# A change to a kernel

A Trainium2 kernel in raw Bass. Each change is traced through the code before it is run; then its result is given, and at the end why.

## The inputs

From the reference program:

~~~python
kernel_name = 'mk_gnn_ffn_d2_gnn_r8_93c998'
~~~

The reference program's inputs, by name, type and shape:

~~~text
x: float32 [6250, 256]
src: int32 [100000]
dst: int32 [100000]
L0_gnn_W: float32 [8, 256, 32]
L0_gnn_bW: float32 [8, 32]
L0_gnn_a_src: float32 [8, 32]
L0_gnn_a_dst: float32 [8, 32]
L0_gnn_a_bias: float32 [8]
L0_ffn_Wg: float32 [256, 8]
L0_ffn_bg: float32 [8]
L0_ffn_W1: float32 [8, 256, 512]
L0_ffn_b1: float32 [8, 512]
L0_ffn_W2: float32 [8, 512, 256]
L0_ffn_b2: float32 [8, 256]
L1_gnn_W: float32 [8, 256, 32]
L1_gnn_a: float32 [8, 160]
L1_ffn_W_fx: float32 [256, 512]
L1_ffn_b_fx: float32 [512]
L1_ffn_W_x: float32 [256, 512]
L1_ffn_b_x: float32 [512]
L1_ffn_W_slice: float32 [64, 64]
L1_ffn_b_slice: float32 [64]
L1_ffn_W_q: float32 [64, 64]
L1_ffn_W_k: float32 [64, 64]
L1_ffn_W_v: float32 [64, 64]
L1_ffn_W_out: float32 [512, 256]
L1_ffn_b_out: float32 [256]
L1_ffn_temperature: float32 [1, 8, 1, 1]
~~~

## The kernel

This version passes the check below. Parts that the changes do not touch are left out, as marked.

~~~python
from contextlib import ExitStack
import concourse.bass as bass
from concourse import mybir
ALU = mybir.AluOpType
ACT = mybir.ActivationFunctionType
AX = mybir.AxisListType
F32 = mybir.dt.float32
BF16 = mybir.dt.bfloat16
I32 = mybir.dt.int32
U32 = mybir.dt.uint32
P = 128
N, F = 6250, 256
H, DH = 8, 32
E = 100000
FC = F // P
NT = -(-N // P)
TAIL = N - (NT - 1) * P
LANES, COLS = 125, 800
assert LANES * COLS == E
RING = 8
ET = -(-((E + NT * (P - 1)) // P) // RING) * RING
GW = F + H
# ... lines 23 to 26 left out
CODE = 8
# ... lines 28 to 33 left out
SG, SD = 64, 64
INNER = H * SD
STOP = 99
class Pack:
# ... lines 38 to 41 left out
    def sb(self, name, shape, dt=F32):
        return self.stack.enter_context(self.nc.sbuf_tensor(name, shape, dt))
    def ps(self, name, shape, dt=F32):
        return self.stack.enter_context(self.nc.psum_tensor(name, shape, dt))
    def sem(self, name):
        s = Pack.layer[1].enter_context(self.nc.semaphore(name))
        Pack.layer[0].append(s)
        return s
    def pool_dma_sem(self, name):
        return Pack.whole.enter_context(self.nc.semaphore(name))
class Link:
    def __init__(self, eng, sem):
        self.eng, self.sem, self.n = eng, sem, 0
# ... lines 55 to 64 left out
        def _(pool):
            for s in sems:
                pool.sem_clear(s)
    stack.close()
    Pack.layer = ([], stack)
def constants(nc, top):
    c = {}
    c["ident"] = top.sb("ident", [P, P])
    c["negid"] = top.sb("negid", [P, P])
    c["sel"] = top.sb("sel", [KC, H, P], BF16)
    c["slot"] = top.sb("slot_row", [P, P])
# ... lines 76 to 97 left out
def triangles(nc, m, c):
    c["before"] = m.sb("before", [P, P])
    c["upto"] = m.sb("upto", [P, P])
    cleared = m.sem("triangles_cleared")
    with nc.Block() as block:
        @block.gpsimd
        def _(pool):
            pool.memset(c["before"][:, :], 0.0).then_inc(cleared, 1)
            pool.memset(c["upto"][:, :], 0.0).then_inc(cleared, 1)
            pool.wait_ge(cleared, 2)
            for name, cmp in (("before", ALU.is_ge), ("upto", ALU.is_gt)):
                pool.affine_select(out=c[name][:, :], in_=c[name][:, :], compare_op=cmp, fill=1.0,
                                   base=0, pattern=[[-1, P]], channel_multiplier=1)
def selectors(nc, c):
    with ExitStack() as st:
        m = Pack(nc, st)
        node = m.sb("node_no", [P, CODE], I32)
# ... lines 115 to 119 left out
        numbered, link_sem, made, turned = (m.sem(n) for n in ("nodes_numbered", "sel_link", "sel_made",
# ... lines 121 to 123 left out
            def _(pool):
                pool.iota(node[:, :], pattern=[[0, CODE]], base=0, channel_multiplier=1)\
                    .then_inc(numbered, 1)
# ... lines 127 to 152 left out
            def _(pe):
                pe.wait_ge(made, 1)
                for h in range(H):
                    mm = pe.transpose(banks[h // 4][0:KC, h % 4 * P:(h % 4 + 1) * P], col[:, h, :],
                                      c["ident"][:, :])
                mm.then_inc(turned, 1)
# ... lines 159 to 166 left out
        self.link = top.sem(f"order_link{tag}")
# ... lines 168 to 173 left out
        self.scattered = [top.pool_dma_sem(f"scattered{tag}{h}") for h in range(2)]
# ... lines 175 to 206 left out
    link = Link(dve, o.link)
# ... lines 208 to 263 left out
    link(dve.scalar_tensor_tensor(out=o.addr[:, :], in0=b["hi"][:, :], scalar=float(ET),
                                  in1=b["run"][:, :], op0=ALU.mult, op1=ALU.add))
# ... lines 266 to 278 left out
        mm = pe.matmul(b[bank][0:1, 0:half], c["ones"][0:NT - 1, 0:1],
                       b["ge"][0:NT - 1, h * half:(h + 1) * half], start=True, stop=True)
# ... lines 281 to 305 left out
def sort_buffers(nc, stack, tag, o):
# ... lines 307 to 309 left out
    made = m.sem(f"pads_made{tag}")
    with nc.Block() as block:
        @block.vector
        def _(dve):
            dve.memset(pads[:, :, 0].bitcast(F32), float(2 * P + P)).then_inc(made, 1)
            dve.memset(pads[:, :, 1], N).then_inc(made, 1)
        @block.gpsimd
        def _(pool):
            pool.iota(b["tcount"][:, :], pattern=[[1, ET]], base=0, channel_multiplier=0,
                      allow_small_or_imprecise_dtypes=True)
        @block.sync
        def _(sp):
            sp.wait_ge(made, 2)
            order_loads(sp, o, pads[:, :, :])
            sp.wait_ge(o.loaded, 32)
            sp.wait_ge(o.padded, 16)
# ... lines 326 to 331 left out
            def _(dve):
                order_vector(dve, o, b, c, tid_row)
            @block.tensor
            def _(pe):
                order_tensor(pe, o, b, c)
def norm_stats(nc, top, tag, x, mv, rstd, save=None):
    with ExitStack() as st:
# ... lines 339 to 342 left out
        saved = m.sem(f"x_saved{tag}")
        did, var_ready, rooted = (m.sem(f"norm_{n}{tag}") for n in ("stat_done", "var_ready", "rooted"))
        with nc.Block() as block:
# ... lines 346 to 358 left out
            def _(act):
                act.wait_ge(var_ready, 2)
                act.activation(root[:, :], mv[:, :, 1], ACT.Sqrt, bias=eps[:, 0:1]).then_inc(rooted, 1)
            @block.sync
            def _(sp):
                if save is not None:
                    sp.dma_start(node_dram(save), x[:, :, :]).then_inc(saved, 16)
                    sp.wait_ge(saved, 16)
# ... lines 367 to 378 left out
def project(nc, tag, c, x, mv, rstd, wcat, brow, width, evacuate, extra=None):
    with ExitStack() as st:
# ... lines 381 to 388 left out
        s = {n: m.sem(f"proj_{n}{tag}") for n in names}
        with nc.Block() as block:
            @block.vector
            def _(dve):
                def body(t, k):
                    dve.wait_ge(s["xn_free"], t + 1)
                    dve.tensor_scalar(xn[:, k, :], tile_of(x, t), col_of(mv[:, :, 0], t),
                                      col_of(rstd, t), ALU.subtract, ALU.mult).then_inc(s["xn_ready"], 1)
                pairs(dve, NT, body)
                if extra:
                    extra["vector"](dve)
            @block.scalar
            def _(act):
                def turned(t, k):
                    act.wait_ge(s["turned"], t + 1)
                    act.activation(xt[:, k, :, :], tps[k], ACT.Copy).then_inc(s["xt_ready"], 1)
# ... lines 405 to 415 left out
            def _(pe):
                pe.sem_inc(s["xn_free"], 2)
                def turn(t, k):
# ... lines 419 to 450 left out
            @block.gpsimd
            def _(pool):
                if extra:
                    extra["gpsimd"](pool, s["rows_ready"])
# ... lines 455 to 467 stand in the diff
        lg_t = m.sb(f"lg_t{tag}", [KC, 2, P], BF16)
        tmax = m.sb(f"tmax{tag}", [P, 2, H])
        drop = m.sb(f"drop{tag}", [P, 2, 2, H])
        scale = m.sb(f"scale{tag}", [P, 4, H])
# ... lines 472 to 484 stand in the diff
        arrived = [m.pool_dma_sem(f"arrived{tag}{i}") for i in range(R)]
        lo = lst[:, :, 0].bitcast(F32)
        class At:
            def __init__(self, it, k, lag, ids=None):
                j = k - lag
                self.slot = j % R
                self.t = it * R + j
                self.first = isinstance(it, int) and self.t == 0
                self.live = not isinstance(it, int) or 0 <= self.t < ET
                self.round = it + j // R
                if ids is not None and self.live:
# ... lines 496 to 508 stand in the diff
                ids = node_tiles(eng, engine, it) if engine is not None else None
                for k in range(n):
                    body(it, k, ids)
# ... lines 512 to 518 stand in the diff
                    a = At(it, k, lag, ids)
                    if a.live and stage is not None:
                        stage(a)
            return body
        def node(table, a):
            return table[:, bass.ds(a.tid, 1), :].rearrange("p a b -> p (a b)")
        with nc.Block() as block:
            @block.sync
            def _(sp):
                sp.dma_start(lst[:, :, :], order.sorted.rearrange("(p t) c -> p t c", p=P))\
                    .then_inc(s["list_in"], 16)
            @block.gpsimd
            def _(pool):
# ... lines 532 to 539 left out
                def encode(it, h):
                    half = slice(h * W, (h + 1) * W)
                    pool.wait_ge(s["bits_in"], it * 2 + (h + 1))
                    pool.sem_inc(s["passed"], 1)
                    pool.tensor_copy(lg[:, half, H:KC - 1], bits[:, half, :]).then_inc(s["coded"], 1)
                def gather(k):
                    pool.indirect_dma_start(
                        got[:, k, :], None, table,
                        bass.IndirectOffsetOnAxis(ap=idx[:, k // W, k % W:k % W + 1], axis=0),
                    ).then_inc(arrived[k], 16)
                def weigh(a):
                    q = a.slot % 4
                    pool.wait_ge(s["ex_in"], a.n)
                    pool.tensor_tensor(wv[:, q, :, 0:DH],
# ... lines 554 to 559 stand in the diff
                    if k % W == 0:
                        for j in range(W):
                            pool.wait_ge(arrived[k + j], it * 16)
                            pool.sem_inc(s["passed"], 1)
                        stage(it, k // W)
                    gather(k)
                    if k == 0:
                        encode(it - 1, 1)
                    if k == W:
                        encode(it, 0)
                stage(0, 0)
                stage(0, 1)
# ... lines 572 to 589 stand in the diff
                dve.memset(mrun[:, :, :], -3e38).then_inc(s["cleared"], 1)
                dve.memset(lg[:, :, KC - 1], 1.0).then_inc(s["cleared"], 1)
                dve.wait_ge(s["cleared"], 3)
                dve.wait_ge(s["list_in"], 16)
                def select(a):
                    if a.slot % (R // 2) == 0:
                        half = slice(a.slot, a.slot + R // 2)
                        cols = slice(a.t, a.t + R // 2) if isinstance(a.t, int) else bass.ds(a.t, R // 2)
                        if not isinstance(a.t, int) or a.t >= R:
                            dve.wait_ge(s["coded"], a.round * 2 + (a.slot // (R // 2) - 1))
                        dve.tensor_tensor(bits[:, half, :],
                                          lst[:, cols, 0:1].to_broadcast([P, R // 2, CODE]),
                                          c["bits"][:, :, :].to_broadcast([P, R // 2, CODE]),
                                          ALU.bitwise_and).then_inc(s["bits_in"], 1)
                    if not isinstance(a.t, int) or a.t >= R:
                        dve.wait_ge(s["sums"], a.t + (1 - R))
                    dve.tensor_scalar(hot[:, a.slot, :], c["slot"][:, :], col_of(lo, a.t), None,
# ... lines 607 to 616 stand in the diff
                                      ALU.max).then_inc(s["leaked"], 1)
                def maximum(a):
                    k = a.slot % 2
# ... lines 620 to 625 stand in the diff
                        .then_inc(s["rise_in"], 1)
                    dve.tensor_tensor(run, run, tmax[:, k, :], ALU.max).then_inc(s["mrun_in"], 1)
                def fade(a):
                    dve.wait_ge(s["scaled"], a.n)
                    if not a.first:
                        dve.wait_ge(s["added"], a.t)
                    dve.tensor_tensor(sums_of(a), sums_of(a),
                                      scale[:, a.slot % 4, :].unsqueeze(2).to_broadcast([P, H, VW]),
                                      ALU.mult).then_inc(s["faded"], 1)
                def add(a):
                    dve.wait_ge(s["sums"], a.n)
                    dve.wait_ge(s["faded"], a.n)
                    dve.tensor_tensor(sums_of(a), sums_of(a),
                                      p_sum[:, 0:H * VW].rearrange("p (h d) -> p h d", h=H),
# ... lines 640 to 653 stand in the diff
                    act.wait_ge(s["differed"], a.n)
                    act.activation(d, d, ACT.Abs).then_inc(s["absed"], 1)
                def slope(a):
# ... lines 657 to 671 stand in the diff
                    act.wait_ge(s["ramped"], a.n)
                    act.activation(scale[:, a.slot % 4, :], drop[:, k, 1, :], ACT.Exp, scale=-1.0)\
                        .then_inc(s["scaled"], 1)
                def weights(a):
# ... lines 676 to 684 stand in the diff
                def turn(a):
                    pe.wait_ge(s["selected"], a.n)
                    if not a.first:
                        pe.wait_ge(s["copied"], a.t)
                    pe.transpose(p_turn[:, 0:P], hot[:, a.slot, :], c["ident"][:, :])\
                        .then_inc(s["turned"], 1)
                def sums(a):
                    pe.wait_ge(s["weighted"], a.n)
                    if not a.first:
                        pe.wait_ge(s["added"], a.t)
                    pe.matmul(p_sum[:, 0:H * VW], hot[:, a.slot, :],
# ... lines 696 to 730 stand in the diff
                    pe.wait_ge(s["coded"], a.round * 2 + (1 + a.slot // (R // 2)))
                    if not a.first:
                        pe.wait_ge(s["lgt_in"], a.t)
                    pe.transpose(p_lgt[0:KC, 0:P], lg[:, a.slot, :], c["ident"][:, :])\
                        .then_inc(s["lgt"], 1)
                def offsets(a):
                    if not a.first:
# ... lines 738 to 744 stand in the diff
                        pe.wait_ge(s["tmax_in"], a.t)
                    pe.wait_ge(s["lgt_in"], a.n)
                    for h in range(H):
# ... lines 748 to 755 stand in the diff
    with ExitStack() as st:
        m = Pack(nc, st)
        den = m.sb(f"den{tag}", [P, NT * H])
        ls = m.sem(f"divide_link{tag}")
        back = m.sem(f"back{tag}")
        rows = acc[:, :, :, :].rearrange("p t h d -> p (t h) d")
        with nc.Block() as block:
            @block.sync
            def _(sp):
                if reload is not None:
                    sp.dma_start(x[:, :, :], reload).then_inc(back, 16)
            @block.vector
            def _(dve):
                link = Link(dve, ls)
                link(dve.tensor_scalar(den[:, :], rows[:, :, DH], EPS_S, None, ALU.add))
                link(dve.reciprocal(den[:, :], den[:, :]))
                link(dve.tensor_tensor(rows[:, :, 0:DH], rows[:, :, 0:DH],
                                       den[:, :].unsqueeze(2).to_broadcast([P, NT * H, DH]), ALU.mult))
                if reload is not None:
                    dve.wait_ge(back, 16)
                flat = x[:, :, :].rearrange("p t (h d) -> p (t h) d", h=H)
                link(dve.tensor_tensor(flat, flat, rows[:, :, 0:DH], ALU.add))
def routed_ffn(nc, tag, c, x, mv, rstd, I, scatter):
    TG = 4
    with ExitStack() as st:
# ... lines 781 to 801 left out
        py = [m.ps(f"p_y{i}", [P, 512]) for i in range(2)]
        names = ("w_in", "xn_ready", "turned", "xt_ready", "gated", "gate_link", "masked",
                 "mask_turned", "mask_in", "hid", "gelued", "y", "taken", "hold")
        s = {n: m.sem(f"ffn_{n}{tag}") for n in names}
# ... lines 806 to 811 left out
        with nc.Block() as block:
# ... lines 813 to 826 left out
            def _(pool):
                scatter(pool)
# ... lines 829 to 839 left out
                    def link(ins):
                        n[0] += 1
                        ins.then_inc(s["gate_link"], 1)
                        dve.wait_ge(s["gate_link"], g * GL + n[0])
                        dve.sem_inc(s["hold"], 1)
# ... lines 845 to 873 left out
            def _(act):
                act.sem_inc(s["gelued"], 2)
                act.wait_ge(s["w_in"], loaded)
                def group(g, nt):
                    w = nt * P
                    for f in range(FC):
                        act.wait_ge(s["turned"], g * FC + f + 1)
                        act.activation(xt[:, f, 0:w], tp[f][:, 0:w], ACT.Copy).then_inc(s["xt_ready"], 1)
                    for e in range(XP):
# ... lines 883 to 887 left out
                        if e == 0:
                            act.wait_ge(s["mask_turned"], g + 1)
                            act.activation(mt[:, 0:w], pm[0:XP, 0:w], ACT.Copy).then_inc(s["mask_in"], 1)
                groups(act, group)
            @block.tensor
            def _(pe):
# ... lines 894 to 941 left out
                    for e in range(1, XP):
                        if e + 1 < XP:
                            up(e + 1)
                        down(e)
# ... lines 946 to 958 stand in the diff
                for f in range(FC):
                    sp.dma_start(wcat[:, f, 0:F].rearrange("p (h d) -> p h d", h=H),
# ... lines 961 to 984 stand in the diff
                                               AX.X, ALU.add))
    return wcat, a45
def slice_weights(nc, m, c, I):
    w = {}
# ... lines 989 to 995 left out
    with ExitStack() as st:
# ... lines 997 to 1006 left out
        ld, ls, turned, copied, made = (k.sem(n) for n in ("w2_loaded", "w2_link", "wx_turned",
                                                          "wx_copied", "wlog_made"))
        with nc.Block() as block:
            @block.sync
            def _(sp):
                feat = lambda n: I[n].rearrange("(f p) n -> p f n", p=P)
                row = lambda n: I[n].rearrange("(a n) -> a n", a=1)
                sp.dma_start(wx[:, :, :], feat("L1_ffn_W_x")).then_inc(ld, 16)
                sp.dma_start(w["fx"][:, :, :], feat("L1_ffn_W_fx")).then_inc(ld, 16)
                sp.dma_start(w["bfx"][:, :], row("L1_ffn_b_fx")).then_inc(ld, 16)
                sp.dma_start(w["bout"][:, :], row("L1_ffn_b_out")).then_inc(ld, 16)
                sp.dma_start(bs[:, :], row("L1_ffn_b_slice")).then_inc(ld, 16)
                sp.dma_start(ws[:, :], I["L1_ffn_W_slice"]).then_inc(ld, 16)
                sp.dma_start(bx[:, :], I["L1_ffn_b_x"].rearrange("(h d) -> d h", d=SD),
                             allow_slow_non_contiguous=True).then_inc(ld, 16)
                for i, n in enumerate(("W_q", "W_k", "W_v")):
                    sp.dma_start(w["qkv"][:, i, :], I[f"L1_ffn_{n}"]).then_inc(ld, 16)
                sp.dma_start(w["out"][:, :, :], I["L1_ffn_W_out"].rearrange("(h d) n -> d h n", d=SD)).then_inc(ld, 16)
                sp.dma_start(rt[:, :], I["L1_ffn_temperature"].rearrange("a h b c -> (a h b c)")
                             .partition_broadcast(P)).then_inc(ld, 16)
            @block.tensor
            def _(pe):
                pe.wait_ge(ld, 16 * 12)
# ... lines 1030 to 1044 left out
                mm.then_inc(made, 1)
            @block.scalar
            def _(act):
                for h in range(H):
                    act.wait_ge(turned, h + 1)
                    act.activation(wxt[:, h, :], pt[h % 2][0:SD, 0:F], ACT.Copy).then_inc(copied, 1)
            @block.vector
            def _(dve):
                link = Link(dve, ls)
                dve.wait_ge(ld, 16 * 12)
                link(dve.tensor_scalar(rt[:, :], rt[:, :], 0.1, 5.0, ALU.max, ALU.min))
                link(dve.reciprocal(rt[:, :], rt[:, :]))
                dve.wait_ge(made, 1)
                heads = lambda r: r.rearrange("p (h g) -> p h g", h=H)
# ... lines 1059 to 1068 left out
        mo = m.sb("mixed", [P, H // 2, F])
# ... lines 1070 to 1076 left out
def slice_sums(nc, c, x, mv, rstd, w, sw, sx, nrm):
    with ExitStack() as st:
# ... lines 1079 to 1091 left out
        s = {n: m.sem(f"ss_{n}") for n in names}
        heads = lambda r: r.rearrange("p (h g) -> p h g", h=H)
        wide = lambda r: r.unsqueeze(2).to_broadcast([P, H, SG])
        with nc.Block() as block:
            @block.vector
            def _(dve):
                def normal(t, k):
                    dve.wait_ge(s["added"], t + 1)
                    dve.tensor_scalar(xn[:, k, :], tile_of(x, t), col_of(mv[:, :, 0], t),
                                      col_of(rstd, t), ALU.subtract, ALU.mult).then_inc(s["xn_ready"], 1)
                def body(t, k):
                    normal(t, k)
                    dve.wait_ge(s["logit"], t + 1)
                    dve.tensor_reduce(mx[:, k, :], heads(pl[k][:, :]), AX.X, ALU.max).then_inc(s["max_in"], 1)
                    dve.wait_ge(s["max_in"], t + 1)
                    dve.tensor_tensor(heads(ex[:, k, :]), heads(pl[k][:, :]), wide(mx[:, k, :]),
                                      ALU.subtract).then_inc(s["shifted"], 1)
                    dve.wait_ge(s["exp_in"], t + 1)
                    dve.tensor_reduce(sm[:, k, :], heads(ex[:, k, :]), AX.X, ALU.add).then_inc(s["sum_in"], 1)
# ... lines 1111 to 1121 left out
            def _(act):
                def body(t, k):
                    act.wait_ge(s["turned"], t + 1)
                    act.activation(xt[:, k, :, :].rearrange("p f n -> p (f n)"), tp[:, 0:F],
                                   ACT.Copy).then_inc(s["xt_ready"], 1)
                    act.wait_ge(s["shifted"], t + 1)
                    act.activation(ex[:, k, :], ex[:, k, :], ACT.Exp).then_inc(s["exp_in"], 1)
                pairs(act, NT, body)
            @block.tensor
            def _(pe):
# ... lines 1132 to 1135 left out
                def body(t, k):
                    last = isinstance(t, int)
                    rows = TAIL if last else P
# ... lines 1139 to 1150 left out
                    mine = tile_of(sw, t)[0:rows, :]
# ... lines 1152 to 1159 left out
def slice_mix(nc, c, w, sx, nrm, mo):
    with ExitStack() as st:
# ... lines 1162 to 1166 left out
        at = m.sb("att", [SG, INNER])
# ... lines 1168 to 1173 left out
        heads = lambda r: r.rearrange("p (h g) -> p h g", h=H)
# ... lines 1175 to 1207 left out
            def _(act):
                act.wait_ge(dl, 9)
                act.activation(at[:, :], at[:, :], ACT.Exp, scale=scale).then_inc(mv_, 1)
            @block.sync
            def _(sp):
                sp.wait_ge(dl, 18)
                sp.wait_ge(mv_, 1)
                sp.dma_start(mo[SG:P, :, :], mh[:, :, :]).then_inc(mv_, 16)
                sp.wait_ge(mv_, 17)
# ... lines 1217 to 1255 left out
def slice_back(nc, c, x, w, sw, mo, out):
    C = INNER // P
    with ExitStack() as st:
# ... lines 1259 to 1264 left out
        s = {n: m.sem(f"sb_{n}") for n in names}
        with nc.Block() as block:
# ... lines 1267 to 1284 left out
            def _(pool):
                pool.sem_inc(s["turned"], 2)
                def body(t, k):
                    pool.wait_ge(s["turned"], t + 1)
                    pool.sem_inc(s["hold"], 1)
                    pool.tensor_copy(here[:, k, :], tile_of(sw, t)).then_inc(s["here_in"], 1)
                pairs(pool, NT, body)
            @block.scalar
            def _(act):
                act.sem_inc(s["wt_in"], 2)
                def body(t, k):
                    act.wait_ge(s["turned"], t + 3)
                    act.activation(wt[:, k, :, :].rearrange("p q n -> p (q n)"), tp[k][:, :],
                                   ACT.Copy).then_inc(s["wt_in"], 1)
                pairs(act, NT, body)
            @block.vector
            def _(dve):
                dve.sem_inc(s["taken"], 2)
                def body(t, k):
                    dve.wait_ge(s["out_ready"], t + 1)
                    dve.tensor_tensor(tile_of(x, t), tile_of(x, t), po[k][:, 0:F], ALU.add)\
                        .then_inc(s["taken"], 1)
                pairs(dve, NT, body)
            @block.sync
            def _(sp):
                step = (NT - 1) // 4
                for i in range(4):
                    sp.wait_ge(s["taken"], (i + 1) * step + 2)
                    sp.dma_start(node_dram(out[i * step * P:(i + 1) * step * P, :]),
                                 x[:, i * step:(i + 1) * step, :]).then_inc(s["stored"], 16)
                sp.wait_ge(s["taken"], NT + 2)
                sp.dma_start(out[(NT - 1) * P:N, :], x[0:TAIL, NT - 1, :]).then_inc(s["stored"], 16)
                sp.wait_ge(s["stored"], 80)
def node_dram(a):
    return a.rearrange("(t p) w -> p t w", p=P)
def attention_weights(nc, top, m, c, W, bW, a_src, a_dst, a_bias, x_in, x, o):
# ... lines 1321 to 1325 left out
    ld, xl, cl, ls = m.sem("w0_loaded"), top.sem("x_loaded"), m.sem("x_cleared"), m.sem("w0_link")
    with nc.Block() as block:
        @block.sync
        def _(sp):
            for f in range(FC):
                sp.dma_start(wcat[:, f, 0:F].rearrange("p (h d) -> p h d", h=H),
                             W[:, f * P:(f + 1) * P, :].rearrange("h p d -> p h d")).then_inc(ld, 16)
            sp.dma_start(brow[:, 0:F], bW.rearrange("(a h) d -> a (h d)", a=1)).then_inc(ld, 16)
            sp.dma_start(asrc[:, :], a_src.rearrange("h d -> (h d)").partition_broadcast(P)).then_inc(ld, 16)
            sp.dma_start(adst[:, :], a_dst.rearrange("h d -> (h d)").partition_broadcast(P)).then_inc(ld, 16)
            sp.dma_start(ab[:, :], a_bias.rearrange("(a h) -> a h", a=1)).then_inc(ld, 16)
            sp.wait_ge(cl, 1)
            sp.dma_start(x[:, 0:NT - 1, :], node_dram(x_in[0:(NT - 1) * P, :])).then_inc(xl, 16)
            sp.dma_start(x[0:TAIL, NT - 1, :], x_in[(NT - 1) * P:N, :]).then_inc(xl, 16)
            sp.wait_ge(xl, 32)
        @block.vector
        def _(dve):
            link = Link(dve, ls)
            dve.memset(x[:, NT - 1, :], 0.0).then_inc(cl, 1)
            dve.wait_ge(ld, 96)
            for vec, at in ((asrc, F), (adst, F + H)):
                for f in range(FC):
                    link(dve.tensor_tensor(tmp[:, :], wcat[:, f, 0:F], vec[:, :], ALU.mult))
                    link(dve.tensor_reduce(wcat[:, f, at:at + H],
                                           tmp[:, :].rearrange("p (h d) -> p h d", h=H), AX.X, ALU.add))
                link(dve.tensor_tensor(tmp[0:1, :], brow[0:1, 0:F], vec[0:1, :], ALU.mult))
                link(dve.tensor_reduce(brow[0:1, at:at + H],
                                       tmp[0:1, :].rearrange("p (h d) -> p h d", h=H), AX.X, ALU.add))
# ... lines 1354 to 1371 stand in the diff
        with nc.Block() as block:
            @block.vector
            def _(dve):
                link = Link(dve, sem)
                part = lambda i: key8[:, :, i * H:(i + 1) * H]
                link(dve.tensor_copy(part(0), near8[:, :, :]))
                link(dve.tensor_tensor(rest[:, :, :], near8[:, :, :], part(0), ALU.subtract))
                link(dve.tensor_copy(part(1), rest[:, :, :]))
                link(dve.tensor_tensor(rest[:, :, :], rest[:, :, :], part(1), ALU.subtract))
                link(dve.tensor_copy(part(2), rest[:, :, :]))
# ... lines 1382 to 1397 left out
def build(nc, I, out):
    with ExitStack() as whole:
        Pack.whole = whole
        Pack.layer = ([], whole.enter_context(ExitStack()))
# ... lines 1402 to 1406 left out
        tid = [top.sb(f"tid{i}", [1, ET], I32) for i in range(2)]
        table = nc.dram_tensor("table", (NT * P, GW), F32).ap()
        with ExitStack() as sort_stack:
            so = Pack(nc, sort_stack)
            triangles(nc, so, c)
            orders = [Order(nc, so, "A", I["dst"], I["src"]), Order(nc, so, "B", I["src"], I["dst"])]
            stage = [(so.sb(f"sidx{i}", [LANES, 2, RING], I32), so.sb(f"spay{i}", [LANES, 2, RING, 2], I32))
                     for i in range(2)]
            with ExitStack() as st:
# ... lines 1416 to 1421 left out
                rows = m.sb("rows0", [P, NT, GW])
                near8 = m.sb("near8", [P, NT, H])
                key8 = m.sb("key8", [P, NT, 3 * H], BF16)
# ... lines 1425 to 1436 left out
                acc = rows[:, :, :].rearrange("p t (h d) -> p t h d", h=H)
# ... lines 1438 to 1443 left out
        if STOP > 2:
            saved = nc.dram_tensor("saved_x", (NT * P, F), F32).ap()
            with ExitStack() as st:
                m = Pack(nc, st)
                norm_stats(nc, top, "2", x, mv, rstd, save=saved)
                wcat, a45 = pair_weights(nc, m, c, I["L1_gnn_W"], I["L1_gnn_a"])
                rows = m.sb("rows1", [P, NT, GW])
                near8 = m.sb("near8_1", [P, NT, H])
                key8 = m.sb("key8_1", [P, NT, 3 * H], BF16)
                place = x[:, :, :].bitcast(BF16)
                parts = [place[:, :, 0:F], place[:, :, F:2 * F], m.sb("part3", [P, NT, F], BF16)]
                rest = m.sb("rest_rows", [P, 2, F])
                link, hold = m.sem("split_rows_link"), m.sem("split_rows_hold")
                def evac(act, t, k, ps):
                    act.activation(tile_of(rows, t), ps[:, 0:GW], ACT.Copy)
                    return act.activation(tile_of(near8, t), ps[:, GW:GW + H], ACT.Copy)
                project(nc, "2", c, x, mv, rstd, wcat, None, 272, evac, extra={
# ... lines 1461 to 1470 stand in the diff
                m = Pack(nc, st)
                norm_stats(nc, top, "3", x, mv, rstd)
                w = slice_weights(nc, m, c, I)
                slice_attention(nc, top, c, x, mv, rstd, w, out)
            return
        final = top.sem("final")
        with nc.Block() as block:
            @block.sync
            def _(sp):
                sp.dma_start(node_dram(out[0:(NT - 1) * P, :]), x[:, 0:NT - 1, :]).then_inc(final, 16)
                sp.dma_start(out[(NT - 1) * P:N, :], x[0:TAIL, NT - 1, :]).then_inc(final, 16)
                sp.wait_ge(final, 32)
# ... lines 1483 to 1503 left out
~~~

## The check

Each version is built for the chip and then run in the instruction-level simulator with its race detector on. The run must end, and the outputs must be finite and agree with the reference within bounds. A version can fail by a data race, a semaphore race, a deadlock, NaN or inf, wrong values, a read of memory that it has not written, or a refusal by the build. The simulator fills memory that was never written with NaN and refuses most reads of bytes that still belong to an earlier tile. The race detector takes semaphore waits and drains, with what follows from them, as order. Queue order serves between TensorE's matmuls and transposes, except in the row-tile case below; on another engine it does not order a compute instruction's write after an earlier compute instruction's read, whatever the distance. It also counts as data races, when nothing orders them, two engines on one PSUM bank and 32-partition quadrant, reads included; two matmuls from different row tiles of one tiling mode into one bank and quadrant; and two Pool instructions in which different Q7 cores both read or both write the same 16 partitions, the cores being counted from each operand's start partition. A wait on an engine's compute instruction covers its earlier compute instructions. Most reads of SBUF or PSUM bytes last written under another tensor's name are refused, padding included.

## Change 1, to the kernel above

~~~diff
--- before.py
+++ after.py
@@ -455,13 +455,15 @@
 def edge_phase(nc, tag, c, order, tid_row, table, acc, key8, key_parts=None, a45=None):
     pairwise = key_parts is not None
     R = RING
+    width = GW + F if pairwise else GW
+    DRAIN = 8 if pairwise else 4
     with ExitStack() as st:
         m = Pack(nc, st)
         lst = m.sb(f"list{tag}", [P, ET, 2], I32)
         idx = m.sb(f"idx{tag}", [P, 2, R // 2], I32)
-        got = m.sb(f"got{tag}", [P, R, GW])
+        got = m.sb(f"got{tag}", [P, R, width])
         hot = m.sb(f"hot{tag}", [P, R, P])
-        hot_t = m.sb(f"hot_t{tag}", [P, 4, P], BF16)
+        hot_t = m.sb(f"hot_t{tag}", [P, R, P], BF16)
         lg = m.sb(f"lg{tag}", [P, R, KC])
         bits = m.sb(f"code{tag}", [P, R, CODE], I32)
         sloped = m.sb(f"sloped{tag}", [P, 2, H])
@@ -472,13 +474,13 @@
         wv = m.sb(f"wv{tag}", [P, 4, H, VW])
         mrun = m.sb(f"mrun{tag}", [P, NT, H], BF16)
         if pairwise:
-            other_t = m.sb(f"other_t{tag}", [P, 2, F])
             pair = m.sb(f"pair{tag}", [P, 2, 2, F])
+            dot = m.sb(f"dot{tag}", [P, 4, H])
         p_turn, p_pair, p_x, p_lgt, p_z, p_sum = (
             m.ps(f"{n}{tag}", [P, 512]) for n in ("p_turn", "p_pair", "p_x", "p_lgt", "p_z", "p_sum"))
         p_max = m.ps(f"p_max{tag}", [P, H, P])
         names = ("list_in", "cleared", "staged", "bits_in", "coded", "passed", "selected", "turned", "copied", "rowed",
-                 "others", "differed", "absed", "termed", "sloped", "leaked", "lgt", "lgt_in", "spread",
+                 "differed", "absed", "mixing", "mixed", "dotted", "termed", "sloped", "leaked", "lgt", "lgt_in", "spread",
                  "tmax_in", "rise_in", "mrun_in", "ramped", "scaled", "offset", "ex_in",
                  "weighted", "sums", "faded", "added")
         s = {n: m.sem(f"edge_{n}{tag}") for n in names}
@@ -496,13 +498,14 @@
                     self.tid = ids[j]
                 self.n = self.t + 1
         def node_tiles(eng, engine, it):
-            lo_, hi_ = (0 if isinstance(it, int) and it == 0 else -4,
+            lo_, hi_ = (0 if isinstance(it, int) and it == 0 else -DRAIN,
                         0 if isinstance(it, int) and it > 0 else R)
             first = it * R + lo_
             row = tid_row[0:1, first:first + hi_ - lo_] if isinstance(it, int) \
                 else tid_row[0:1, bass.ds(first, hi_ - lo_)]
             _, values = nc.values_load_multi_w_load_instructions(
-                row, engines=[engine], min_val=0, max_val=NT - 1)
+                row, engines=[engine], min_val=0, max_val=NT - 1,
+                skip_runtime_bounds_check_because="a sum of NT - 1 comparisons, each 0 or 1")
             return {lo_ + i: v for i, v in enumerate(values)}
         def steps(eng, body, engine=None):
             def one(it, n):
@@ -512,7 +515,7 @@
             one(0, R)
             with eng.Fori(1, ET // R) as it:
                 one(it, R)
-            one(ET // R, 4)
+            one(ET // R, DRAIN)
         def run_stages(stages):
             def body(it, k, ids):
                 for lag, stage in stages:
@@ -554,6 +557,18 @@
                                        got[:, a.slot, 0:F].rearrange("p (h d) -> p h d", h=H),
                                        wv[:, q, :, DH:VW].to_broadcast([P, H, DH]), ALU.mult)\
                         .then_inc(s["weighted"], 1)
+                def mix(a):
+                    k = a.slot % 2
+                    pool.wait_ge(s["absed"], a.n)
+                    pool.tensor_tensor(pair[:, k, 0, :], pair[:, k, 0, :], a45[:, 0, :], ALU.mult)\
+                        .then_inc(s["mixing"], 1)
+                    pool.wait_ge(s["mixing"], a.n)
+                    pool.tensor_tensor(pair[:, k, 0, :], pair[:, k, 0, :], pair[:, k, 1, :], ALU.add)\
+                        .then_inc(s["mixed"], 1)
+                def mix_beside(it, k):
+                    a = At(it, k, 3)
+                    if pairwise and a.live:
+                        mix(a)
                 def refill(it, k, weighed):
                     pool.wait_ge(s["weighted"], weighed)
                     pool.sem_inc(s["passed"], 1)
@@ -572,18 +587,22 @@
                 encode(0, 0)
                 for k in range(R):
                     gather(k)
+                for k in range(3, R):
+                    mix_beside(0, k)
                 with pool.Fori(1, ET // R) as it:
                     for k in range(R):
                         a = At(it, k, R)
                         weigh(a)
                         if k >= 1:
                             refill(it, k - 1, a.t)
+                        mix_beside(it, k)
                     refill(it, R - 1, it * R)
-                weigh(At(ET // R, 0, R))
-                pool.wait_ge(s["weighted"], ET - R + 1)
-                encode(ET // R - 1, 1)
-                for k in range(1, R):
+                for k in range(R):
                     weigh(At(ET // R, k, R))
+                    if k == 0:
+                        pool.wait_ge(s["weighted"], ET - R + 1)
+                        encode(ET // R - 1, 1)
+                    mix_beside(ET // R, k)
             @block.vector
             def _(dve):
                 dve.memset(acc[:, :, :, :], 0.0).then_inc(s["cleared"], 1)
@@ -607,10 +626,18 @@
                                       ALU.is_equal).then_inc(s["selected"], 1)
                 def differ(a):
                     k = a.slot % 2
-                    dve.wait_ge(s["others"], a.n)
-                    dve.tensor_tensor(pair[:, k, 0, :], p_pair[:, 0:F], other_t[:, k, :], ALU.subtract)
-                    dve.tensor_tensor(pair[:, k, 1, :], p_pair[:, 0:F], other_t[:, k, :],
-                                      ALU.mult).then_inc(s["differed"], 1)
+                    mine = p_pair[:, k * F:(k + 1) * F]
+                    dve.wait_ge(s["rowed"], a.n)
+                    if not isinstance(a.t, int) or a.t >= 2:
+                        dve.wait_ge(s["dotted"], a.t - 1)
+                    dve.tensor_tensor(pair[:, k, 0, :], mine, got[:, a.slot, 0:F], ALU.subtract)
+                    dve.tensor_tensor(pair[:, k, 1, :], mine, got[:, a.slot, GW:width], ALU.mult)\
+                        .then_inc(s["differed"], 1)
+                def dots(a):
+                    dve.wait_ge(s["mixed"], a.n)
+                    dve.tensor_reduce(dot[:, a.slot % 4, :],
+                                      pair[:, a.slot % 2, 0, :].rearrange("p (h d) -> p h d", h=H),
+                                      AX.X, ALU.add).then_inc(s["dotted"], 1)
                 def leaky(a):
                     dve.wait_ge(s["sloped"], a.n)
                     dve.tensor_tensor(lg[:, a.slot, 0:H], p_x[:, 0:H], sloped[:, a.slot % 2, :],
@@ -620,6 +647,8 @@
                     dve.wait_ge(s["spread"], a.n)
                     dve.tensor_reduce(tmax[:, k, :], p_max[:, :, :], AX.X, ALU.max)\
                         .then_inc(s["tmax_in"], 1)
+                def rise(a):
+                    k = a.slot % 2
                     dve.wait_ge(s["tmax_in"], a.n)
                     run = node(mrun, a)
                     dve.tensor_tensor(drop[:, k, 0, :], tmax[:, k, :], run, ALU.subtract)\
@@ -640,14 +669,15 @@
                                       ALU.add).then_inc(s["added"], 1)
                 def sums_of(a):
                     return acc[:, bass.ds(a.tid, 1), :, :].rearrange("p a h d -> p (a h) d")
-                plan = ((2, differ), (4, fade), (3, maximum), (2, leaky), (4, add), (0, select)) \
-                    if pairwise else ((0, select), (2, leaky), (4, fade), (3, maximum), (4, add))
+                plan = ((8, fade), (5, leaky), (2, differ), (8, add), (6, maximum), (3, dots), (6, rise),
+                        (0, select)) if pairwise else \
+                    ((0, select), (2, leaky), (3, maximum), (4, fade), (3, rise), (4, add))
                 steps(dve, run_stages(plan), mybir.EngineType.DVE)
             @block.scalar
             def _(act):
                 def copy(a):
                     act.wait_ge(s["turned"], a.n)
-                    act.activation(hot_t[:, a.slot % 4, :], p_turn[:, 0:P], ACT.Copy)\
+                    act.activation(hot_t[:, a.slot, :], p_turn[:, 0:P], ACT.Copy)\
                         .then_inc(s["copied"], 1)
                 def absolute(a):
                     d = pair[:, a.slot % 2, 0, :]
@@ -657,15 +687,11 @@
                     act.wait_ge(s["termed"], a.n)
                     act.activation(sloped[:, a.slot % 2, :], p_x[:, 0:H], ACT.Copy, scale=SLOPE)\
                         .then_inc(s["sloped"], 1)
-                def others(a):
-                    act.wait_ge(s["rowed"], a.n)
-                    act.activation(other_t[:, a.slot % 2, :], p_pair[:, F:2 * F], ACT.Copy)\
-                        .then_inc(s["others"], 1)
                 def turn_logits(a):
                     act.wait_ge(s["lgt"], a.n)
                     act.activation(lg_t[:, a.slot % 2, :], p_lgt[0:KC, 0:P], ACT.Copy)\
                         .then_inc(s["lgt_in"], 1)
-                def fade(a):
+                def ramp(a):
                     k = a.slot % 2
                     act.wait_ge(s["rise_in"], a.n)
                     act.activation(drop[:, k, 1, :], drop[:, k, 0, :], ACT.Relu).then_inc(s["ramped"], 1)
@@ -676,9 +702,8 @@
                     act.wait_ge(s["offset"], a.n)
                     act.activation(wv[:, a.slot % 4, :, DH:VW].rearrange("p h d -> p (h d)"),
                                    p_z[:, 0:H], ACT.Exp, scale=-1.0).then_inc(s["ex_in"], 1)
-                plan = ((1, copy), (2, absolute), (4, weights), (2, slope), (3, fade), (1, others),
-                         (2, turn_logits)) if pairwise else \
-                    ((1, copy), (4, weights), (2, slope), (2, turn_logits), (3, fade))
+                plan = ((7, weights), (2, absolute), (1, copy), (5, turn_logits), (4, slope), (6, ramp)) \
+                    if pairwise else ((1, copy), (4, weights), (2, slope), (2, turn_logits), (3, ramp))
                 steps(act, run_stages(plan))
             @block.tensor
             def _(pe):
@@ -696,35 +721,29 @@
                               wv[:, a.slot % 4, :, :].rearrange("p h d -> p (h d)"),
                               start=True, stop=True).then_inc(s["sums"], 1)
                 def rows(a):
+                    k = a.slot % 2
                     pe.wait_ge(arrived[a.slot], a.round * 16 + 16)
                     pe.wait_ge(s["copied"], a.n)
-                    if not a.first:
-                        pe.wait_ge(s["differed"], a.t)
-                    pe.transpose(p_pair[:, F:F + P], got[:, a.slot, 0:P], c["ident"][:, :])
-                    pe.transpose(p_pair[:, F + P:2 * F], got[:, a.slot, P:F], c["ident"][:, :])
-                    for f in range(FC):
-                        for i in range(3):
-                            part = node(key_parts[i], a)[:, f * P:(f + 1) * P]
-                            mm = pe.matmul(p_pair[:, f * P:(f + 1) * P], part, hot_t[:, a.slot % 4, :],
-                                           start=(i == 0), stop=(i == 2))
+                    if not isinstance(a.t, int) or a.t >= 2:
+                        pe.wait_ge(s["differed"], a.t - 1)
+                    for i in range(3):
+                        mm = pe.matmul(p_pair[:, k * F:(k + 1) * F], hot_t[:, a.slot, :],
+                                       node(key_parts[i], a), start=(i == 0), stop=(i == 2))
                     mm.then_inc(s["rowed"], 1)
                 def terms(a):
-                    k = a.slot % 2
                     pe.wait_ge(arrived[a.slot], a.round * 16 + 16)
                     pe.wait_ge(s["copied"], a.n)
                     if not a.first:
                         pe.wait_ge(s["leaked"], a.t)
                     pe.matmul(p_x[:, 0:H], c["ident"][:, :], got[:, a.slot, F:GW], start=True, stop=False)
                     for i in range(3):
-                        mm = pe.matmul(p_x[:, 0:H], hot_t[:, a.slot % 4, :],
+                        mm = pe.matmul(p_x[:, 0:H], hot_t[:, a.slot, :],
                                        node(key8, a)[:, i * H:(i + 1) * H],
                                        start=False, stop=(not pairwise and i == 2))
                     if pairwise:
-                        pe.wait_ge(s["absed"], a.n)
-                        for i in range(2):
-                            for f in range(FC):
-                                mm = pe.matmul(p_x[:, 0:H], pair[:, k, i, f * P:(f + 1) * P],
-                                               a45[:, i, f, :], start=False, stop=(i == 1 and f == FC - 1))
+                        pe.wait_ge(s["dotted"], a.n)
+                        mm = pe.matmul(p_x[:, 0:H], c["ident"][:, :], dot[:, a.slot % 4, :],
+                                       start=False, stop=True)
                     mm.then_inc(s["termed"], 1)
                 def turn_logits(a):
                     pe.wait_ge(s["leaked"], a.n)
@@ -738,7 +757,7 @@
                         pe.wait_ge(s["ex_in"], a.t)
                     pe.matmul(p_z[:, 0:H], c["negid"][:, :], lg[:, a.slot, 0:H], start=True, stop=False)
                     pe.wait_ge(s["mrun_in"], a.n)
-                    pe.matmul(p_z[:, 0:H], hot_t[:, a.slot % 4, :], node(mrun, a),
+                    pe.matmul(p_z[:, 0:H], hot_t[:, a.slot, :], node(mrun, a),
                               start=False, stop=True).then_inc(s["offset"], 1)
                 def spread(a):
                     if not a.first:
@@ -748,8 +767,8 @@
                         mm = pe.matmul(p_max[:, h, :], c["sel"][:, h, :], lg_t[:, a.slot % 2, :],
                                        start=True, stop=True)
                     mm.then_inc(s["spread"], 1)
-                plan = ((1, turn), (4, offsets), (3, spread), (2, terms), (4, sums), (1, rows),
-                         (2, turn_logits)) if pairwise else \
+                plan = ((6, spread), (7, offsets), (1, turn), (5, turn_logits), (4, terms), (1, rows),
+                        (7, sums)) if pairwise else \
                     ((1, turn), (4, offsets), (2, terms), (3, spread), (2, turn_logits), (4, sums))
                 steps(pe, run_stages(plan), mybir.EngineType.PE)
 def divide_and_add(nc, tag, x, acc, reload=None):
@@ -946,13 +965,13 @@
                 groups(pe, group)
 def pair_weights(nc, m, c, W, a):
     wcat = m.sb("wcat1", [P, FC, 272])
-    a45 = m.sb("a45", [P, 2, FC, H])
+    a45 = m.sb("a45", [P, 2, F])
     with ExitStack() as st:
         k = Pack(nc, st)
         av = k.sb("a_rows", [P, H, 5 * DH])
         vec = k.sb("a_sums", [P, 2, H, DH])
         tmp = k.sb("wtmp1", [P, H, DH])
-        ld, ls, cleared, scattered = (k.sem(n) for n in ("w1_loaded", "w1_link", "a45_cleared", "a45_in"))
+        ld, ls = k.sem("w1_loaded"), k.sem("w1_link")
         with nc.Block() as block:
             @block.sync
             def _(sp):
@@ -961,24 +980,16 @@
                                  W[:, f * P:(f + 1) * P, :].rearrange("h p d -> p h d")).then_inc(ld, 16)
                 sp.dma_start(av[:, :, :].rearrange("p h k -> p (h k)"),
                              a.rearrange("h k -> (h k)").partition_broadcast(P)).then_inc(ld, 16)
-                sp.wait_ge(cleared, 1)
-                for i in range(2):
-                    for h in range(H):
-                        at = h * DH % P
-                        sp.dma_start(a45[at:at + DH, i, h * DH // P, h:h + 1],
-                                     a[h, (3 + i) * DH:(4 + i) * DH].rearrange("(d b) -> d b", b=1),
-                                     ).then_inc(scattered, 16)
-                sp.wait_ge(scattered, 16 * 2 * H)
             @block.vector
             def _(dve):
                 link = Link(dve, ls)
                 part = lambda i: av[:, :, i * DH:(i + 1) * DH]
                 heads = lambda r: r.rearrange("p (h d) -> p h d", h=H)
-                dve.memset(a45[:, :, :, :], 0.0).then_inc(cleared, 1)
                 dve.wait_ge(ld, 16 * (FC + 1))
                 link(dve.tensor_tensor(vec[:, 0, :, :], part(1), part(2), ALU.add))
                 link(dve.tensor_tensor(vec[:, 1, :, :], part(0), part(2), ALU.subtract))
                 for i in range(2):
+                    link(dve.tensor_copy(heads(a45[:, i, :]), part(3 + i)))
                     for f in range(FC):
                         link(dve.tensor_tensor(tmp[:, :, :], heads(wcat[:, f, 0:F]), vec[:, i, :, :], ALU.mult))
                         link(dve.tensor_reduce(wcat[:, f, F + i * H:F + (i + 1) * H], tmp[:, :, :],
@@ -1354,18 +1365,41 @@
             link(dve.tensor_tensor(brow[0:1, F + H:F + 2 * H], brow[0:1, F + H:F + 2 * H], ab[:, :],
                                    ALU.add))
     return wcat, brow
-def store_table(nc, tag, c, table, rows):
-    done = None
+def store_table(nc, tag, c, table, rows, a5=None):
+    G = 7
+    width = GW if a5 is None else GW + F
     with ExitStack() as st:
-        s = Pack(nc, st).sem(f"table_stored{tag}")
+        m = Pack(nc, st)
+        s = m.sem(f"table_stored{tag}")
+        made = m.sem(f"scaled_rows_made{tag}")
+        stored = [m.sem(f"scaled_rows_stored{tag}{k}") for k in range(2)]
+        ring = m.sb(f"scaled_rows{tag}", [P, 2, G, F]) if a5 is not None else None
         with nc.Block() as block:
             @block.sync
             def _(sp):
-                sp.dma_start(node_dram(table[0:(NT - 1) * P, :]), rows[:, 0:NT - 1, :]).then_inc(s, 16)
-                sp.dma_start(table[(NT - 1) * P:N, :], rows[0:TAIL, NT - 1, :]).then_inc(s, 16)
-                for at, w in ((0, P), (P, P), (2 * P, GW - 2 * P)):
+                sp.dma_start(node_dram(table[0:(NT - 1) * P, :])[:, :, 0:GW], rows[:, 0:NT - 1, :]).then_inc(s, 16)
+                sp.dma_start(table[(NT - 1) * P:N, 0:GW], rows[0:TAIL, NT - 1, :]).then_inc(s, 16)
+                pieces = range(0, width, P)
+                for at in pieces:
+                    w = min(P, width - at)
                     sp.dma_start(table[N:NT * P, at:at + w], c["zeros"][0:NT * P - N, 0:w]).then_inc(s, 16)
-                sp.wait_ge(s, 80)
+                if a5 is not None:
+                    for g in range(NT // G):
+                        k, t, n = g % 2, g * G, G if g < NT // G - 1 else G - 1
+                        sp.wait_ge(made, g + 1)
+                        sp.dma_start(node_dram(table[t * P:(t + n) * P, :])[:, :, GW:width],
+                                     ring[:, k, 0:n, :]).then_inc(stored[k], 16)
+                    sp.dma_start(table[(NT - 1) * P:N, GW:width], ring[0:TAIL, k, G - 1, :]).then_inc(s, 16)
+                    for k in range(2):
+                        sp.wait_ge(stored[k], 16 * -(-(NT // G - k) // 2))
+                sp.wait_ge(s, 16 * (2 + len(pieces) + (a5 is not None)))
+            @block.vector
+            def _(dve):
+                for g in range(NT // G if a5 is not None else 0):
+                    if g >= 2:
+                        dve.wait_ge(stored[g % 2], 16 * (g // 2))
+                    dve.tensor_tensor(ring[:, g % 2, :, :], rows[:, g * G:(g + 1) * G, 0:F],
+                                      a5.unsqueeze(1).to_broadcast([P, G, F]), ALU.mult).then_inc(made, 1)
 def split3(nc, tag, key8, near8, rest):
     with ExitStack() as st:
         sem = Pack(nc, st).sem(f"split_link{tag}")
@@ -1461,10 +1495,11 @@
                     "vector": lambda dve: None, "tensor": lambda pe: None,
                     "gpsimd": lambda pool, ready: split_rows(pool, rows, parts, rest, link, hold, ready),
                 })
-                store_table(nc, "2", c, table, rows)
+                pair_table = nc.dram_tensor("pair_table", (NT * P, GW + F), F32).ap()
+                store_table(nc, "2", c, pair_table, rows, a45[:, 1, :])
                 split3(nc, "2", key8, near8, m.sb("rest8_1", [P, NT, H]))
                 acc = rows[:, :, :].rearrange("p t (h d) -> p t h d", h=H)
-                edge_phase(nc, "2", c, orders[1], tid[1], table, acc, key8, parts, a45)
+                edge_phase(nc, "2", c, orders[1], tid[1], pair_table, acc, key8, parts, a45)
                 divide_and_add(nc, "2", x, acc, reload=node_dram(saved))
         if STOP > 3:
             with ExitStack() as st:
~~~

### Trace

1. The hunks in order.
- Setup: `width` 520 and `DRAIN` 8 for pairwise; `got` widens; `hot_t` goes to 8 slots; `other_t` goes and `dot` comes; semaphores `mixing`, `mixed`, `dotted` are added.
- `node_tiles`/`steps`: the drain is 8 trips.
- Pool: `mix` on `pair` at lag 3, placed in the prologue, loop and tail.
- DVE: `differ` reads `p_pair` halves and `got`; `dots` is new; `maximum` is split into `maximum` and `rise`; new plans.
- ACT: `hot_t` slot, `others` removed, new plan.
- PE: `rows`, `terms`, `offsets` operands and a new plan.
- `pair_weights`: `a45` is [P,2,F], copied by DVE instead of scattered by DMA.
- `store_table`: a third column block through `ring`. `build`: `pair_table`.

2. Space. `got` grows 8448 to 16640 bytes, `hot_t` by 1024, `a45` by 1920, `dot` by 128; `other_t` frees 2048. Net is about 9 KiB. The large known names (`x` 50176, `rows1` 51744, `part3` 25088, `got` 16640, the two lists and `tid` 13312, and the rest) reach roughly 190 KB against about 208 KiB usable. `ring` is 14336 and is released before the edge phase. No space fault appears.

3. `store_table`. NT = 49 and G = 7, so there are 7 groups. Group 6 has k = 0, t = 42, n = 6, and the tail DMA takes `ring[0:TAIL, 0, 6, :]`, tile 48. Ring reuse: g = 2 waits `stored[0]` 16, g = 6 waits 48. The final waits are 64 and 48, matching four and three DMAs. Pieces for 520 columns start at 0, 128, 256, 384, 512, so `s` reaches 16*(2+5+1) = 128. For phase one it is 3 pieces, 80. Counts agree, and every column of `pair_table` gets written.

4. Arithmetic. `a45[:,0]` is part 3 and `a45[:,1]` is part 4. The pair rows give |mine-other|*a4 + mine*(other*a5), reduced per head, then added through the identity in `terms`. `rows` with `hot_t` stationary gives edges on partitions, which fits `got`. Values are consistent.

5. Could `rows(t)` collide with `differ(t-1)` in `p_pair`? Both halves are 2*256*4 = 2048 bytes, one bank, and the Trainium skill's PSUM page says different columns of one bank and quadrant still collide. `pe.wait_ge(s["differed"], a.t - 1)` covers only `differ(t-2)`. But `rows(t)` also waits `copied` for t, and ACT's plan puts `(2, absolute)` before `(1, copy)`: at step t+1, `absolute(t-1)` waits `differed >= t`, then `copy(t)` is issued. That chain closes it.

6. `pair` reuse. `differ(t)` waits `dotted >= t-1`, so `dots(t-2)` is done, and with it `mix(t-2)`, the last reader of both rows. `absolute`, both Pool instructions and `dots` are chained by `differed`, `absed`, `mixing`, `mixed`. Closed.

7. Deadlock, with S the step. PE's last stage `sums(S-7)` waits for Pool's `weigh(S-7)`, first in Pool step S+1. Pool must first finish `mix(S-3)`, which needs `absolute(S-3)` of ACT step S-1. Then it needs `ex_in(S-7)` from ACT step S, given by `offsets(S-7)`, earlier in the same PE step. `rows(S-1)` needs the gather of tile S-1, issued at Pool step S before `mix` (or at the end of the previous trip for slot 7). `turn_logits(8r+4)` at step 8r+9 needs `encode(r,1)`, issued at that Pool step after `weigh(8r+1)`, which needs ACT step 8r+8. No cycle appears.

8. `hot_t` has 8 slots: `copy(t)` at step t+1 follows `weights(t-6)`, whose `offset` is later than `offsets(t-8)`, the old reader. `hot` is guarded by the `sums` wait. A gather over `got` for tile S-1 follows `weigh(S-9)`, whose `ex_in` follows the other reads of `got` for tile S-9. `wv` and `scale` also hold.

9. `mrun`. The writer is `dve.tensor_tensor(run, run, tmax[:, k, :], ALU.max)` in `rise(t)`. The reader is `pe.matmul(p_z[:, 0:H], hot_t[:, a.slot, :], node(mrun, a), ...)` in `offsets`. The edge order is sorted, so tiles 0 and 1 normally have one tid and the addresses coincide. Is `rise(t)` ordered after `offsets(t-1)` has read? The `mrun_in` wait gives only read-after-write.

10. In the old pairwise plan PE ran `(4, offsets)` before `(3, spread)`. `maximum(t)` waited `spread(t)`, so it also covered `offsets(t-1)`. The new plan is `((6, spread), (7, offsets), ...`. At step 7 PE issues `spread(1)`, then `offsets(0)`. DVE at step 7 runs `maximum(1)`, waiting `spread >= 2`, then `dots(4)`, then `rise(1)`. The `spread` wait no longer covers `offsets(0)`.

11. Does another wait before `rise(1)` supply the edge? `leaky(2)` waits `sloped(2)`, ACT step 6. `differ(5)` waits `rowed(5)`, PE step 6. `dots(4)` waits `mixed(4)`, which needs `absed(4)`, ACT step 6; the prologue `mix_beside(0, 7)` follows no `weigh`. `rise` waits only its own `tmax_in`. None reaches `offset(0)`, issued at PE step 7.

12. A middle trip S: `fade(S-8)` and `add(S-8)` wait on `scaled(S-8)` and `sums(S-8)`, both for tile S-8. `mixed(S-3)` follows Pool's `weigh(S-8)`, hence `offset(S-8)`. Nothing brings `offset(S-7)` before `rise(S-6)`. The write of `mrun` for t and the read for t-1 stay unordered on almost every trip. An early write would also mix a newer maximum into the older weights.

13. Forecast: building and scheduling should succeed, and the `p_pair` bank is saved by ACT order. The swapped `spread`/`offsets` order leaves a write-after-read on `mrun` from tile 1 onward with no semaphore path. The race detector should report it before any value comparison, ahead of possible wrong values.

Verdict before the run: it fails with a data race (chance of passing: 7 in 100).

### Result

The version failed with a data race.

~~~text
RaceCondition: Single-core race (core 0)
WRITE(mrun2) without proper synchronization with prior op READ(mrun2) which is PE instruction #17407, but this WRITE is only synchronized with PE instructions through #17405.
Prior Instruction I-6804 :  PE Matmult out=[dt.float32@p_z2_set:[[512, 128], [1, 8]]] in=[dt.bfloat16@mrun2_set:R[PE_tmp_6802][[392, 128], [1, 8]], dt.bfloat16@hot_t2_set:[[1024, 128], [1, 128]]] start_tensor_calc=False stop_tensor_calc=True tile_size=(128, 128) tile_position=(0, 0)  update:S[edge_offset2]++1
Current Instruction I-5650 : DVE TensorTensor out=[dt.bfloat16@mrun2_set:R[DVE_tmp_5648][[392, 128], [1, 8]]] in=[dt.bfloat16@mrun2_set:R[DVE_tmp_5648][[392, 128], [1, 8]], dt.float32@tmax2_set+8:[[16, 128], [1, 8]]] op=AluOpType.max  update:S[edge_mrun_in2]++1
~~~

## Trying a fix

Steps 9 to 12 found this: PE #17407 is the `mrun2` read of `offsets(0)`, #17405 the last matmul of `spread(1)`, the most that the DVE write in `rise(1)` waits for. Putting `offsets` before `spread` supplies the edge through existing waits, as in the single-key plan.

~~~diff
--- before.py
+++ after.py
@@ -768,5 +768,5 @@
                                        start=True, stop=True)
                     mm.then_inc(s["spread"], 1)
-                plan = ((6, spread), (7, offsets), (1, turn), (5, turn_logits), (4, terms), (1, rows),
+                plan = ((7, offsets), (6, spread), (1, turn), (5, turn_logits), (4, terms), (1, rows),
                         (7, sums)) if pairwise else \
                     ((1, turn), (4, offsets), (2, terms), (3, spread), (2, turn_logits), (4, sums))
~~~

`spread(t)` now follows `offsets(t-1)`, so the `spread` wait in `maximum(t)` covers the read before `rise(t)` writes. The new risk is a cycle: `offsets(S-7)` needs `mrun_in` from DVE step S-1 and `ex_in(S-8)` from ACT step S-1, neither of which needs `spread(S-6)`. The reuse of `tmax`, `drop`, `lg_t` and `wv` stays covered. Counts and space do not change. A hidden second fault in the other new lags is the remaining doubt. Chance of passing: 88 in 100.

The patched version passed the check.

The run confirms that `offsets` before `spread` clears the race and ends without deadlock; the patched version was not run on a chip. The patch cures the fault: the `spread` wait again covers the read of `mrun`. It gives up the change's order of these two stages, so `spread(t)` now also stands behind the waits of `offsets(t-1)`. The tile numbers in the cause are inferred from the code. No other printed place shows the slip.

## Why change 1 failed

The deciding rule, from the check and the message, is that a write needs a path of waits or drains after an earlier read on another engine. Before the change no wait of DVE named that read: PE's queue put `offsets(t-1)` ahead of `spread(t)`, and DVE's wait on `spread` covered both. The Trainium skill's overview calls engines unsynchronized and concurrent access to the same memory a real hazard. A chip would be exposed too: a late `offsets` would subtract the newer maximum, shrinking tile t-1's weights against `acc`.

The trace in hindsight. Steps 10 and 11 decided it: the swapped PE order, then the search of DVE's other waits at step 7, which recounts correctly.

Step 6 is false in "the last reader of both rows": `mix(t-2)` is last on row 1, but `dots(t-2)` reads row 0 afterwards; the `dotted` wait covers both.

Step 2 is false in "the two lists and `tid` 13312": ET is 832, so one `list` of 6656 bytes plus two `tid` rows of 3328 give 13312. Its total near 190 KB partly rests on left-out allocations, but the run shows the build fits.

The patched version, which only exchanges two entries of PE's plan, settles the doubts on space, values, deadlock, `p_pair` and `hot_t` as far as the check reaches.

To carry over. When a software pipeline's stages are reordered on one engine, list every buffer whose write-after-read order was implied by a wait on a later stage of that engine, and check that the instruction which each such wait counts still comes after the read, or that another path orders the write.
